# A change to a kernel

A Trainium2 kernel in raw Bass. Each change is traced through the code before it is run; then its result is given, and at the end why.

## The inputs

From the reference program:

~~~python
kernel_name = 'mk_seq_preln_d4_jaxref_r8_e7dad8'
~~~

The reference program's inputs, by name, type and shape:

~~~text
L0_attn_x: float32 [1, 2048, 128]
L0_attn_decay_logit: float32 [128]
L0_attn_W: float32 [128, 128]
L0_attn_b: float32 [128]
L0_attn_conv_w: float32 [128, 1, 5]
L0_attn_conv_b: float32 [128]
L0_ffn_gate_w: float32 [16, 128]
L0_ffn_w1: float32 [16, 128, 64]
L0_ffn_w3: float32 [16, 128, 64]
L0_ffn_w2: float32 [16, 64, 128]
L1_attn_W_qkv: float32 [128, 384]
L1_attn_ln_gamma: float32 [8]
L1_attn_ln_beta: float32 [8]
L1_attn_W_proj: float32 [128, 128]
L1_attn_b_proj: float32 [128]
L1_ffn_gate_w: float32 [16, 128]
L1_ffn_w_gate: float32 [16, 128, 64]
L1_ffn_w_up: float32 [16, 128, 64]
L1_ffn_w_down: float32 [16, 64, 128]
L1_ffn_ws_gate: float32 [128, 64]
L1_ffn_ws_up: float32 [128, 64]
L1_ffn_ws_down: float32 [64, 128]
L2_attn_W_qkva: float32 [384, 128]
L2_attn_gamma: float32 [128]
L2_ffn_Wg: float32 [128, 8]
L2_ffn_bg: float32 [8]
L2_ffn_W1: float32 [8, 128, 256]
L2_ffn_b1: float32 [8, 256]
L2_ffn_W2: float32 [8, 256, 128]
L2_ffn_b2: float32 [8, 128]
L3_attn_proj_mat: float32 [8, 128]
L3_attn_wq: float32 [128, 128]
L3_attn_bq: float32 [128]
L3_attn_wk: float32 [128, 128]
L3_attn_bk: float32 [128]
L3_attn_wv: float32 [128, 128]
L3_attn_bv: float32 [128]
L3_attn_wo: float32 [128, 128]
L3_attn_bo: float32 [128]
L3_attn_ln1_g: float32 [128]
L3_attn_ln1_b: float32 [128]
L3_attn_w1: float32 [128, 512]
L3_attn_b1: float32 [512]
L3_attn_w2: float32 [512, 128]
L3_attn_b2: float32 [128]
L3_attn_ln2_g: float32 [128]
L3_attn_ln2_b: float32 [128]
L3_ffn_W1: float32 [128, 512]
L3_ffn_b1: float32 [512]
L3_ffn_W2: float32 [512, 128]
L3_ffn_b2: float32 [128]
~~~

## The kernel

This version passes the check below. Parts that the changes do not touch are left out, as marked.

~~~python
from contextlib import ExitStack
import numpy as np
import concourse.bass as bass
from concourse import mybir
F32 = mybir.dt.float32
F32R = mybir.dt.float32r
BF16 = mybir.dt.bfloat16
U32 = mybir.dt.uint32
ALU = mybir.AluOpType
ACT = mybir.ActivationFunctionType
AX = mybir.AxisListType
P = 128
T = 2048
CH = 512
NC = T // CH
# ... lines 16 to 33 left out
RAW = [
    ("ident", 128), ("wt0", 128), ("mean_q", 32), ("mean_k", 32), ("spread_q", 128), ("spread_k", 128), ("wqk1", 256), ("proj", 128), ("iota", 16),
# ... lines 36 to 80 left out
PIECES = pieces()
# ... lines 82 to 88 left out
FFN0 = Ffn("ffn0", 1, 1, 16, 8, "w1_0", "w3_0", "w2_0", ACT.Silu, 4, 8)
FFN1 = Ffn("ffn1", 3, 3, 16, 9, "wg1", "wu1", "wd1", ACT.Silu, 2, 8, 1, 8)
FFN2 = Ffn("ffn2", 5, 5, 8, 16, "w1_2", None, "w2_2", ACT.Relu, 2, 8, 2)
FFN3 = Ffn("ffn3", 7, 7, 0, 4, "w1_3", None, "w2_3", ACT.Relu)
FFN4 = Ffn("ffn4", 8, 8, 0, 4, "fw1", None, "fw2", ACT.Relu)
FFNS = [FFN0, FFN1, FFN2, FFN3, FFN4]
_blk = _sp = _rt = 0
for _f in FFNS:
# ... lines 97 to 100 left out
    _f.lag = 5 if _f is FFN2 else 3
ROUTED = {f.norm: f for f in FFNS if f.experts}
def build(nc, x_in, w_split, w_exact, w_raw, out):
    with ExitStack() as ctx:
# ... lines 105 to 111 left out
        Z = sb("Z", [P, NC * TL, P])
# ... lines 113 to 120 left out
        XN = sb("XN", [P, TL, P])
# ... lines 122 to 138 left out
        GG, UU = (ctx.enter_context(nc.psum_tensor(name, [P, 2 * CH], F32)) for name in ("gate_banks", "up_banks"))
        G = [GG[:, 0:CH], GG[:, CH:2 * CH]]
        U = [UU[:, 0:CH], UU[:, CH:2 * CH]]
        SP = bank("spread_bank")
        Y = bank("y_bank")
        TN = bank("norm_bank")
        R = bank("route_bank")
# ... lines 146 to 181 left out
        def raw(name, a=0, n=None):
            o, w = RAW_AT[name]
            return WR[:, o + a:o + a + (w - a if n is None else n)]
        ident = raw("ident")
# ... lines 186 to 198 left out
        xn_ready_act = sem("xn_ready_act")
        fills_ready = sem("fills_ready")
        out_stored = sem("out_stored")
        dve_chain = sem("dve_chain")
# ... lines 203 to 206 left out
        xn_ready = sem("xn_ready")
# ... lines 208 to 210 left out
        xl_ready = sem("xl_ready")
# ... lines 212 to 262 left out
        scan_in = sem("scan_in")
# ... lines 264 to 278 left out
        kvf_ready = sem("kvf_ready")
# ... lines 280 to 304 left out
        ON_ACT = ((4, 2), (4, 3), (5, 0))
        def norm_bank(n, c):
            return R if count(n, c) >= count(7, 2) or (n, c) in ON_ACT else TN
        def act_normed(m):
            return NC - NORM_ON_ACT + sum(count(*q) < m for q in ON_ACT)
        def front_source(n):
            return Z if n == 7 else X
        def front_dve(v, chain, n, c, pos):
# ... lines 313 to 322 left out
            if pos == 0:
                if divmod(m - 1, NC) in ON_ACT:
# ... lines 325 to 330 left out
            if pos == 1 and (n, c) not in ON_ACT:
# ... lines 332 to 334 left out
                dst = (lambda j: Z[:, c * TL + j, :]) if n == 6 else (lambda j: XN[:, j, :])
                for j in range(TL):
                    i = nc.vector.tensor_scalar(dst(j), src[:, c * TL + j, :], mv[:, j, 0:1],
# ... lines 338 to 341 left out
                else:
                    i.then_inc(xn_ready, 1)
            if pos == 11 and n == 6:
# ... lines 345 to 348 left out
                i.then_inc(xn_ready, 1)
            if pos == 3:
                v.wait_ge(x32_ready, m + 1)
                if (n, c) not in ON_ACT:
                    nc.vector.tensor_copy(chunk(XH, c, PAD), X32[:, :]).then_inc(xh_ready, 1)
                v.wait_ge(xh_ready, m + 1)
                nc.vector.tensor_tensor(chunk(XL, c, PAD), X32[:, :], chunk(XH, c, PAD).bitcast(F32),
                                        ALU.subtract).then_inc(xl_ready, 1)
            f = ROUTED.get(n)
            if not f:
                return
            E, K = f.experts, f.topk
            r = f.router0 + c
            Rv = R[:, 0:TL * E].rearrange("p (t e) -> p t e", t=TL)
# ... lines 363 to 368 left out
            if pos == 5 and n != 3:
                v.wait_ge(logits_tok, r + 1)
                src = Rv
                if n == 5:
                    if c == 0:
                        chain(nc.vector.tensor_copy(bg_row, R[:, CH - 8:CH]))
# ... lines 375 to 412 left out
        def front_pool(g, chain, n, c, pos):
            m = count(n, c)
            sbase = m + max(0, m - count(6, 0)) if n <= 6 else m + NC
            if pos == 0 or pos == 1 and n == 6:
                g.wait_ge(stats_ready, sbase + pos + 1)
                if divmod(m - 1, NC) in ON_ACT:
                    g.wait_ge(xn_ready_act, act_normed(m))
                on_act = (n, c) in ON_ACT
# ... lines 421 to 431 left out
        def front_act(a, chain, n, c, pos):
            m = count(n, c)
            on_act = (n, c) in ON_ACT
            if pos == 1 and on_act:
# ... lines 436 to 440 left out
                i.then_inc(xn_ready_act, 1)
            if pos == 2:
                a.wait_ge(norm_turned, m + 1)
                if m:
                    a.wait_ge(xl_ready, m)
                if on_act:
                    nc.scalar.activation(chunk(XH, c, PAD), norm_bank(n, c)[:, :], ACT.Copy, scale=gam2 if n == 4 else 1.0)\
                        .then_inc(xh_ready, 1)
                if n == 4:
                    nc.scalar.activation(X32[:, :], norm_bank(n, c)[:, :], ACT.Copy, scale=gam2).then_inc(x32_ready, 1)
                elif n in (6, 7):
                    g_, b_ = ("g1_3", "e1_3") if n == 6 else ("g2_3", "e2_3")
                    nc.scalar.activation(X32[:, :], norm_bank(n, c)[:, :], ACT.Identity, scale=raw(g_), bias=raw(b_))\
                        .then_inc(x32_ready, 1)
                else:
                    nc.scalar.activation(X32[:, :], norm_bank(n, c)[:, :], ACT.Copy).then_inc(x32_ready, 1)
            f = ROUTED.get(n)
            if not f:
                return
            E = f.experts
            r = f.router0 + c
            if pos == 6:
                Rv = R[:, 0:TL * E].rearrange("p (t e) -> p t e", t=TL)
# ... lines 464 to 470 left out
            if pos == 10:
                a.wait_ge(weights_t, r + 1)
                nc.scalar.activation(SCT[:, bass.ds(c % 2 * CH, CH)], R[:, :], ACT.Copy)\
# ... lines 474 to 477 left out
        TN0 = [TN, G[0], G[1], U[0]]
# ... lines 479 to 501 left out
        def first_normalise(v, c):
# ... lines 503 to 506 left out
            i.then_inc(xn_ready, 1)
        def first_turn(pe, c):
            if c < NORM_ON_ACT:
                pe.wait_ge(xn_ready, c + 1)
            else:
                pe.wait_ge(xn_ready_act, c + 1 - NORM_ON_ACT)
            for j in range(TL):
                i = nc.tensor.transpose(TN0[c][:, j * P:(j + 1) * P], Z[:, c * TL + j, :], ident)
# ... lines 515 to 517 left out
        def first_normalise_act(a, c):
# ... lines 519 to 522 left out
            i.then_inc(xn_ready_act, 1)
# ... lines 524 to 533 left out
        def first_low(v, c):
            v.wait_ge(xh_ready, c + 1)
            nc.vector.tensor_tensor(chunk(XL, c, PAD), XF0[c], chunk(XH, c, PAD).bitcast(F32),
                                    ALU.subtract).then_inc(xl_ready, 1)
# ... lines 538 to 548 left out
        def piece_high_act(a, i):
            _, _, _, at_, _, n = PIECES[i]
            a.wait_ge(piece_loaded[i % STAGES], 16 * (i // STAGES + 1))
            nc.scalar.activation(WH[:, at_:at_ + n], STG[:, i % STAGES, 0:n], ACT.Copy).then_inc(piece_high, 1)
        def exact_piece_act(a, i):
            _, _, _, at_, _, n = PIECES[i]
# ... lines 555 to 557 left out
        def taps_act(a, chain):
            for k in range(TAPS):
                nc.scalar.activation(MADE[:, P * (1 + k):P * (2 + k)], ident, ACT.Copy, scale=raw("convw", k, 1))
# ... lines 561 to 577 left out
            nc.vector.tensor_tensor(WL[:, o:o + 2 * P], made, WH[:, o:o + 2 * P].bitcast(F32),
                                    ALU.subtract).then_inc(made_ready, 1)
        LATER_AT = {(1, 1): 0, (1, 4): 1, (2, 1): 2, (2, 4): 3, (3, 1): 4}
        WM32 = buf[11]
        def head_weights(g, chain):
            for row, dst in (("ln_g1", key_g), ("ln_b1", key_b)):
                i = nc.gpsimd.tensor_scalar(dst, raw("head_of_4"), raw(row), 1.0, ALU.mult, ALU.mult)
            chain(i)
        def phase_products(g, chain):
            for j in range(4):
                i = nc.gpsimd.tensor_scalar(WM32[:, j * P:(j + 1) * P], raw("proj"), raw("head_of_4", j, 1),
                                            1.0 / (float(np.sqrt(HD)) * 2.0 * float(np.pi)), ALU.mult, ALU.mult)
            chain(i)
        def phase_parts(g, chain, k):
            wm = WM[:, :, :].rearrange("p j m -> p (j m)")
            rows = slice(32 + 64 * k, 64 + 64 * k)
            if k == 0:
                chain(nc.gpsimd.tensor_scalar(wm, WM32, 1.0, 0.0, ALU.mult, ALU.add))
            else:
                g.wait_ge(hl_ready, block_no(FFN0, 2, 1) + 1)
            i = nc.gpsimd.tensor_tensor(wm[rows, :], WM32[rows, :], wm[rows, :].bitcast(F32), ALU.subtract)
            if k == 0:
                chain(i)
            else:
                i.then_inc(phase_weights, 1)
                g.wait_ge(phase_weights, 1)
        def negated_weights(g, chain):
            g.wait_ge(o_full, NU)
            for k in range(2):
                nc.gpsimd.memset(SHIFT[k], (1 - 2 * k) * ROUND / 32)
            nc.gpsimd.memset(ONES16, 1.0)
            nc.gpsimd.tensor_scalar(WMN[:, :], WM[:, :, :].rearrange("p j m -> p (j m)").bitcast(F32), -1.0, 0.0,
                                    ALU.mult, ALU.add).then_inc(phase_weights, 1)
        def clear_values(g, chain):
            chain(nc.gpsimd.memset(VBF[:, :], 0.0))
            for s_ in range(2):
                nc.gpsimd.memset(VB[64 * s_:64 * s_ + 64, :, :, :, s_, HD].rearrange("p i w q -> p (i w) q"), 1.0)                    .then_inc(values_cleared, 1)
# ... lines 615 to 627 stand in the diff
                    pe.wait_ge(weights_sb, FFN1.router0 + NC)
                elif norm_bank(n, c) is R:
                    pe.wait_ge(oq_read, NC)
                else:
# ... lines 632 to 637 stand in the diff
                i.then_inc(norm_turned, 1)
            f = ROUTED.get(n)
            if not f:
                return
# ... lines 642 to 653 stand in the diff
                    nc.tensor.matmul(R[:, CH - 8:CH], ones[:, :], diag[:, :], start=True, stop=True)
                for j in range(TL):
                    xh, xl = (t_[:, bass.ds(c * CH + PAD + j * P, P)] for t_ in (XH, XL))
                    dst = R[:, j * E:(j + 1) * E]
                    nc.tensor.matmul(dst, xh, gh, start=True, stop=False)
                    nc.tensor.matmul(dst, xl, gh, start=False, stop=False)
# ... lines 660 to 665 stand in the diff
                i.then_inc(weights_t, 1)
        def mm3(dst, w, x, start, stop):
            nc.tensor.matmul(dst, w[0], x[0], start=start, stop=False)
            nc.tensor.matmul(dst, w[0], x[1], start=False, stop=False)
            return nc.tensor.matmul(dst, w[1], x[0], start=False, stop=stop)
        def tail_source(t, c):
            return YS[c % 2] if t == 4 else YT
        def tail_pe(pe, t, c):
            n = count(t, c)
            pe.wait_ge(yt_ready, n + 1)
            if turned["here"]:
                pe.wait_ge(x32_ready, turned["here"])
            if n:
                pe.wait_ge(res_done, n)
            turned["tails"] += 1
            for j in range(TL):
                i = nc.tensor.transpose(TN[:, j * P:(j + 1) * P], tail_source(t, c)[:, j * P:(j + 1) * P], ident)
            i.then_inc(yt_turned, 1)
        def tail_dve(v, chain, t, c):
            n = count(t, c)
            v.wait_ge(yt_turned, n + 1)
            Yv = TN[:, :].rearrange("p (t d) -> p t d", t=TL)
            if t == 6:
                nc.vector.tensor_tensor(tiles(Z, c), tiles(Z, c), Yv, ALU.add).then_inc(res_done, 1)
            elif t == 7:
                chain(nc.vector.tensor_tensor(tiles(Z, c), tiles(Z, c), Yv, ALU.add))
                nc.vector.tensor_tensor(tiles(X, c), tiles(X, c), tiles(Z, c), ALU.add).then_inc(res_done, 1)
            else:
                nc.vector.tensor_tensor(tiles(X, c), tiles(X, c), Yv, ALU.add).then_inc(res_done, 1)
        def y_bank_free(pe, t, c):
            if count(t, c):
                pe.wait_ge(yt_ready, count(t, c))
        def yt_free(eng, t, c):
            if count(t, c):
                eng.wait_ge(yt_turned, count(t, c))
        def block_no(f, c, b):
            return f.block0 + f.blocks * c + b
# ... lines 703 to 709 left out
        SP2, Y2 = [SP[:, :], U[1]], [Y[:, :], U[0]]
        def deep_of(f):
            return f is FFN2
# ... lines 713 to 718 left out
        def spread_bank(f, c, b):
            return SP2[b // f.spread_every % 2] if deep_of(f) else SP[:, :]
        def sum_bank(f, c):
            return Y2[c % 2] if deep_of(f) else Y[:, :]
# ... lines 723 to 743 left out
        def late_start(f, c, b):
            return f in (FFN0, FFN2) and (c, b) == (0, 0)
        def hooks(f, c, b, hook, tail_late):
            if late_start(f, c, b) and f is FFN2:
                hook(LATE_NORM)
            for pos in STEPS_AT[f.blocks].get(b, ()):
# ... lines 750 to 767 left out
        def ffn_second(pe, f, c, b):
# ... lines 769 to 771 left out
            mm3(U[n % 2][:, :], wh(f.gate, b * P), (chunk(XH, c, PAD), chunk(XL, c, PAD)), True, True)\
# ... lines 773 to 784 left out
                    .then_inc(act_done, 1)
        def taken_early(f, c, b):
            return f is FFN1 and c == 0 and b < 2
        def ffn_pe(pe, f, c, hook):
            if c == 0 and f is FFN1:
                pe.wait_ge(o_copied, NU)
            elif c == 0:
                if f is FFN2:
                    pe.wait_ge(yt_ready, count(4, 3))
                else:
                    body_start(pe, f.tail, 0)
                ffn_weights(pe, f)
            pe.wait_ge(xl_ready, count(f.norm, c) + 1)
            def up(c, b):
                ffn_first(pe, f, c, b)
                if f.gate:
                    ffn_second(pe, f, c, b)
            def spread(c, b):
                if b == f.plain_block or b % f.spread_every:
                    return
                n = block_no(f, c, b)
                if b == 0:
                    pe.wait_ge(weights_sb, f.router0 + c + 1)
                if deep_of(f) and in_stage(f, c, b, 4):
                    pe.wait_ge(h_ready, n - 2)
                elif deep_of(f):
                    body_start(pe, f.tail, 0)
                elif in_stage(f, c, b, 1):
                    pe.wait_ge(h_ready, n)
                o = EXACT_AT["sel16"][0] + b // f.spread_every * P
                nc.tensor.matmul(spread_bank(f, c, b), WE[:, o:o + P], SCT[:, bass.ds(c % 2 * CH, CH)],
                                 start=True, stop=True).then_inc(spread_full, 1)
            def down(c, b):
                n = block_no(f, c, b)
                dst = sum_bank(f, c)
                if b == 0:
                    if not deep_of(f):
# ... lines 822 to 827 stand in the diff
                        nc.tensor.matmul(dst, bh, s, start=True, stop=False)
                        nc.tensor.matmul(dst, bl, s, start=False, stop=False)
                pe.wait_ge(hl_ready, n + 1)
                mm3(dst, wh(f.down, b * P), parts(f, n),
                    b == 0 and f.experts != 8, b == f.blocks - 1).then_inc(down_done, 1)
            for b in range(f.blocks):
                if not late_start(f, c, b - 1) and not taken_early(f, c, b):
                    up(c, b)
                if late_start(f, c, b):
                    up(c, 1)
                    if f is FFN0:
                        front_pe(pe, 1, 1, 2)
                    hook(LATE_ROUTE)
                for at_ in lagged(f, c, b, 1 if f.gate else 0):
                    spread(*at_)
                for at_ in lagged(f, c, b, f.lag):
                    down(*at_)
                    if f is FFN0 and at_ == (NC - 1, f.blocks - 3):
                        attn_scores(pe, 0)
                    if f is FFN1 and at_ == (NC - 1, f.blocks - 3):
                        scan_pe(pe, 0)
                    if f is FFN2 and at_ == (NC - 1, f.blocks - 4):
                        pe.wait_ge(phase_weights, 2)
                        pe.wait_ge(act_done, f.block0 + NC * f.blocks)
                        lin_phases(pe, 0)
                hooks(f, c, b, hook, 0)
        def ffn_act(a, chain, f, c, hook):
            if c == 0:
                if f is FFN2:
                    a.wait_ge(yt_ready, count(4, 0))
                elif f is FFN0:
                    body_start(a, f.tail, 0)
            def act(c, b):
                ffn_activate(a, f, c, b)
            def high(c, b):
                n = block_no(f, c, b)
                a.wait_ge(h_ready, n + 1)
# ... lines 865 to 885 left out
            if c == NC - 1:
                if f is FFN0:
                    nc.scalar.activation(early_tables[:, 0:1], zero, ACT.Exp)
                if f is FFN1:
                    scan_act(a, 0)
                if f is FFN2:
                    nc.scalar.activation(junk[:, 0:1], zero, ACT.Sin)
                result(c)
        def ffn_dve(v, chain, f, c, hook):
            if c == 0 and f is FFN1:
# ... lines 896 to 899 left out
            def gate(c, b):
# ... lines 901 to 905 left out
                nc.vector.tensor_tensor(MO[n % 2], AO[n % 2], U[n % 2][:, :], ALU.mult).then_inc(mul_done, 1)
# ... lines 907 to 920 left out
            for b in range(f.blocks):
                if f is FFN0 and (c, b) == (0, 1):
# ... lines 923 to 932 left out
                if (c, b) == (NC - 1, f.blocks - 1):
                    for k in (2, 1):
                        low(nc.vector, v, f, block_no(f, c, f.blocks - k))
                    if f is FFN2:
                        lin_abs(v, 0)
                hooks(f, c, b, hook, 1)
        def low(e_, eng, f, n):
            eng.wait_ge(hh_ready, n + 1)
            if e_ is nc.vector and n:
# ... lines 942 to 946 left out
        def ffn_pool(g, chain, f, c, hook, work):
            for b in range(f.blocks):
                part = LATER_AT.get((c, b), -1) if f is FFN0 else -1
# ... lines 950 to 957 left out
                if f is FFN2 and (c, b) == (0, 6):
# ... lines 959 to 963 left out
                if f is FFN0 and (c, b) == (NC - 1, 5):
# ... lines 965 to 967 left out
        def stage0_pe(pe, c, hook):
            if c == 0:
                pe.wait_ge(made_ready, 1)
            pe.wait_ge(xl_ready, c + 1)
            bank_, e = (Y, SP)[c % 2][:, :], c % 2
            if c >= 2:
                pe.wait_ge(yt_ready, c - 1)
            for k in range(TAPS):
                if k == PAD + 1 and c + 1 < NC:
                    if c < 2:
                        first_turn(pe, c + 2)
                    pe.wait_ge(xl_ready, c + 2)
                if c == NC - 1 and k == 3:
                    front_pe(pe, 1, 0, 2)
                mm3(bank_, wh("taps", k * P), (chunk(XH, c, k), chunk(XL, c, k)), k == 0, False)
            pe.wait_ge(s_low, c + 1)
            mm3(bank_, wh("wt0s"), (rbuf[e][:, :], rbuf[2 + e][:, :]), False, True).then_inc(y_full, 1)
        def stage0_act(a, chain, c, hook):
# ... lines 986 to 989 left out
            nc.scalar.activation(YT[:, :], (Y, SP)[c % 2][:, :], ACT.Identity, bias=bias0).then_inc(yt_ready, 1)
# ... lines 991 to 1007 left out
        UN = 2 * TL
        NU = NC * UN
# ... lines 1010 to 1016 left out
        KM = [B[:, 8:12, :], B[:, 4:8, :]]
# ... lines 1018 to 1033 left out
        def VQ(c):
            return Y if c else R
# ... lines 1036 to 1038 left out
        def attn_early_pe(pe, b):
# ... lines 1040 to 1042 left out
            for step in EARLY_AT.get(b, ()):
# ... lines 1044 to 1046 left out
        def attn_early_act(a, b):
            for step in EARLY_AT.get(b if b != 6 else -1, ()):
# ... lines 1049 to 1055 left out
        def attn_early_dve(v, b):
            if b == 2:
                attn_prepare_dve(v, 0, 2)
            for step in (4, 5):
                if step in EARLY_AT.get(b, ()):
                    attn_prepare_dve(v, 0, step)
        def attn_prepare_pe(pe, c, step):
            xs = (chunk(XH, c, PAD), chunk(XL, c, PAD))
            if step == 0:
                pe.wait_ge(xl_ready, count(2, c) + 1)
# ... lines 1066 to 1068 left out
                else:
                    pe.wait_ge(weights_sb, FFN0.router0 + NC)
                mm3(VQ(c)[:, :], wh("wqk1c", 0), xs, True, True).then_inc(qkv_full, 1)
            if step == 1:
# ... lines 1073 to 1076 left out
                mm3(R[:, :], wh("wqk1c", P), xs, True, True).then_inc(qkv_full, 1)
            if step == 2:
                pe.wait_ge(centred, 2 * c + 2)
                for j in range(TL):
                    for sq, name, at_ in ((sqq, "mean_q", 0), (sqk, "mean_k", NH)):
                        i = nc.tensor.matmul(R[:, j * GR + at_:j * GR + at_ + NH], sq[:, j * P:(j + 1) * P],
# ... lines 1083 to 1090 left out
            if step in (4, 5):
# ... lines 1092 to 1094 left out
                for j in range(TL):
                    i = nc.tensor.matmul(R[:, j * P:(j + 1) * P], (sqq, QN[c % 2])[step - 4][:, j * P:(j + 1) * P],
                                         ident, start=True, stop=True)
                i.then_inc(rstd_full, 1)
        def attn_values_pe(pe, c, half):
# ... lines 1100 to 1104 left out
            for w in range(4):
                i = nc.tensor.transpose(R[:, w * P:(w + 1) * P],
                                        VTD[:, 4 * half + w, :, :].rearrange("p s t -> p (s t)"), ident)
            i.then_inc(v_turned, 1)
        def attn_prepare_act(a, c, step):
            if step in (0, 1):
                src, sq, dst = ((VQ(c), sqq, qc), (R, sqk, kc))[step]
# ... lines 1112 to 1117 left out
                nc.scalar.activation(dst, src[:, :], ACT.Copy).then_inc(centred, 1)
            if step == 2:
                a.wait_ge(var_full, c + 1)
                nc.scalar.activation(sdev, R[:, 0:TL * GR], ACT.Sqrt, bias=epsv).then_inc(var_read, 1)
# ... lines 1122 to 1128 left out
        def attn_spread_act(a, c):
            a.wait_ge(rstd_qk, c + 1)
            if c >= 2:
                a.wait_ge(s_full, UN * (c - 1))
            for dst, at_ in ((sqq, NH), (QN[c % 2], 0)):
                nc.scalar.activation(dst.rearrange("p (t h d) -> p t h d", t=TL, d=HD),
                                     bcast(rstd.rearrange("p (t h) -> p t h", t=TL)[:, :, at_:at_ + NH].unsqueeze(3),
                                           [P, TL, NH, HD]), ACT.Copy).then_inc(rstd_wide, 1)
        def attn_values_act(a, c, half):
            a.wait_ge(v_turned, 2 * c + half + 1)
            a.wait_ge(values_cleared, 2)
            if c:
                a.wait_ge(o_full, UN * (c - 1) + 4 * half + 4)
            src = R[:, :].rearrange("p (x q h d) -> p x q h d", x=4, q=HU, h=2)
# ... lines 1143 to 1147 left out
        def attn_prepare_dve(v, c, step):
# ... lines 1149 to 1151 left out
            if step in (4, 5):
# ... lines 1153 to 1155 left out
                nc.vector.tensor_tensor(x, x, R[:, :], ALU.mult).then_inc(qk_read, 1)
            if step == 5:
                v.wait_ge(qk_read, 2 * c + 2)
                if c >= 2:
                    v.wait_ge(s_full, UN * (c - 1))
                nc.vector.tensor_scalar(QN[c % 2], qc, raw("ln_g1"), raw("ln_b1"), ALU.mult, ALU.add)\
                    .then_inc(qk_ready, 1)
        def attn_keys(eng, c):
# ... lines 1164 to 1166 left out
            if c >= 2:
                eng.wait_ge(s_full, UN * (c - 1))
            elif c == 1:
                eng.wait_ge(yt_ready, count(2, 0))
            for j in ((0, 1) if eng is nc.scalar else (2, 3)):
                dst = KM[c % 2][:, j, :]
                if eng is nc.scalar:
                    i = eng.activation(dst, kc, ACT.Identity, scale=key_g[:, j:j + 1], bias=key_b[:, j:j + 1])
                else:
                    i = eng.tensor_scalar(dst, kc, key_g[:, j:j + 1], key_b[:, j:j + 1], ALU.mult, ALU.add)
            i.then_inc(keys_act if eng is nc.scalar else keys_pool, 1)
        def attn_turn_out(pe, M):
            pe.wait_ge(o_copied, M + 1)
            for k in range(2):
                rows = slice(64 * k, 64 * k + 64)
                i = nc.tensor.transpose(SBW[:, k, out_cols(M)], OT[M % 2][rows, :], ident[rows, rows])
            i.then_inc(o_turned, 1)
        def attn_scores(pe, N):
            if N >= NU:
                return
            u, c, i_ = N % 2, N // UN, N % UN // 2
            if N % UN == 0:
                pe.wait_ge(keys_act, c + 1)
                pe.wait_ge(keys_pool, c + 1)
                pe.wait_ge(qk_ready, c + 1)
            if N:
                pe.wait_ge(s_read, N)
            else:
                pe.wait_ge(act_done, NC * FFN0.blocks)
            if N > LAG:
                pe.wait_ge(o_read, N - LAG)
            if N >= LAG:
                attn_turn_out(pe, N - LAG)
            for w in range(2):
                tok = slice(i_ * P + w * WIN, i_ * P + (w + 1) * WIN)
                for k in range(2):
                    rows = slice(32 * (2 * u + k), 32 * (2 * u + k) + 32)
                    i = nc.tensor.matmul(SB2[w * WIN:(w + 1) * WIN, k, :], QN[c % 2][rows, tok],
                                         KM[c % 2][rows, :, tok], start=True, stop=True)
            i.then_inc(s_full, 1)
        def attn_pe(pe, c, hook):
            def turn(N):
                u = N % 2
                if N >= 2:
# ... lines 1211 to 1216 stand in the diff
                i.then_inc(p_turned, 1)
            def weigh(N):
                tile, u = N // 2, N % 2
                pe.wait_ge(pt_ready, N + 1)
                if N % (UN // 2) == 0:
                    pe.wait_ge(v_placed, N // (UN // 2) + 1)
                if N:
                    pe.wait_ge(o_copied, N)
                for w in range(2):
                    for q in range(4):
                        at_ = q * P + w * WIN
                        i = nc.tensor.matmul(SP[32 * q:32 * q + 2 * (HD + 1), u * P + w * WIN:u * P + (w + 1) * WIN],
                                             VB[:, tile % TL, w, 4 * u + q, :, :].rearrange("p h d -> p (h d)"),
                                             PT[u][:, at_:at_ + WIN], start=True, stop=True)
                i.then_inc(o_full, 1)
            nxt = c + 1 < NC
            for n in range(UN):
                N = c * UN + n
                if n == UN - 1 and c:
                    hook(-1)
                attn_scores(pe, N + 1)
                turn(N)
                if N:
                    weigh(N - 1)
                if n == 0:
                    attn_values_pe(pe, c, 1)
                    if c == 0:
                        hook(-1)
                if nxt:
                    for step in PREPARE_AT.get(n, ()):
                        attn_prepare_pe(pe, c + 1, step)
                if n == 3 and c:
                    attn_turn_pe(pe, c - 1)
                if n == 5 and c:
                    attn_project_pe(pe, c - 1)
                attn_hooks(n, hook)
                if n == 7 and nxt:
                    attn_values_pe(pe, c + 1, 0)
            if not nxt:
# ... lines 1256 to 1261 left out
                pe.wait_ge(xl_ready, count(FFN1.norm, 0) + 1)
# ... lines 1263 to 1275 left out
        def attn_hooks(n, hook):
            for pos in {0: (0,), 1: (4,), 2: (1, 5), 3: (2, 6), 4: (7,), 5: (3, 8), 6: (9,)}.get(n, ()):
                hook(pos)
        def attn_turn_pe(pe, c):
            pe.wait_ge(o_read, (c + 1) * UN)
            if c + 2 < NC:
                pe.wait_ge(v_copied, c + 3)
            for j in range(TL):
                i = nc.tensor.transpose(Y[:, j * P:(j + 1) * P], AT[c % 2][:, j * P:(j + 1) * P], ident)
            i.then_inc(a_turned, 1)
        def attn_project_pe(pe, c):
            pe.wait_ge(piece_ready, READY_AT["wproj"])
            pe.wait_ge(al_ready, c + 1)
            mm3(Y[:, :], wh("wproj"), (rbuf[0][:, :], rbuf[1][:, :]), True, True).then_inc(y_full, 1)
        def attn_out_act(a, c):
# ... lines 1291 to 1293 left out
            nc.scalar.activation(A32w, Y[:, :], ACT.Copy).then_inc(a32_ready, 1)
        def attn_project_act(a, c):
            yt_free(a, 2, c)
            a.wait_ge(y_full, count_y(2, c) + 1)
            nc.scalar.activation(YT[:, :], Y[:, :], ACT.Identity, bias=raw("bproj")).then_inc(yt_ready, 1)
# ... lines 1299 to 1308 left out
        def attn_act(a, chain, c, hook):
# ... lines 1310 to 1313 left out
            def evac(N):
                u = N % 2
                a.wait_ge(p_turned, N + 1)
                if N < 2:
                    a.wait_ge(h_ready, NC * FFN0.blocks)
                else:
                    a.wait_ge(o_full, N - 1)
                nc.scalar.activation(PT[u], U[u], ACT.Copy).then_inc(pt_ready, 1)
            def copy_out(N):
# ... lines 1323 to 1326 left out
                nc.scalar.activation(OT[u], SP[:, u * P:(u + 1) * P], ACT.Copy).then_inc(o_copied, 1)
            for n in range(UN):
                N = c * UN + n
# ... lines 1330 to 1338 left out
                if nxt:
                    for step in COPY_AT.get(n, ()):
# ... lines 1341 to 1362 left out
        def attn_dve(v, chain, c, hook):
# ... lines 1364 to 1379 left out
            for n in range(UN):
                N = c * UN + n
# ... lines 1382 to 1389 left out
                                        bcast(amax_.unsqueeze(3), [P, 2, KG, WIN]), ALU.subtract).then_inc(s_read, 1)
                if N >= LAG:
                    finish(N - LAG)
                if nxt and n == 4:
                    attn_prepare_dve(v, c + 1, 2)
                if nxt and n == 5:
                    attn_prepare_dve(v, c + 1, 4)
                if nxt and n == 6:
                    attn_prepare_dve(v, c + 1, 5)
                if n == 1 and c == 0:
                    hook(-1)
                attn_hooks(n, hook)
                if n == UN - 1 and c:
                    hook(-1)
            if not nxt:
                for M in range(NU - LAG, NU):
                    finish(M)
        def attn_pool(g, chain, c, hook, work):
            for n in range(UN):
                if n == 5:
                    attn_keys(nc.gpsimd, c + 1)
                attn_hooks(n, hook)
                if n == 4 and c:
                    attn_project_pool(g, c - 1)
                if n % 2 and n > 1:
                    work()
            if c == NC - 1:
                attn_project_pool(g, c)
        SB = [(U[0], G[1], G[0]), (U[1], SP, Y)]
        SIG, HS, YS = [buf[7], buf[8]], [buf[9], buf[10]], [buf[11], YT[:, :]]
        junk = VEC[:, 18:20]
        early_tables = VEC[:, 20:22]
        def scan_pe(pe, c):
            if c == 0:
                pe.wait_ge(act_done, FFN1.block0 + NC * FFN1.blocks)
                pe.wait_ge(mul_done, FFN1.block0 + NC * FFN1.blocks)
                pe.wait_ge(piece_ready, READY_AT["wqkva"])
# ... lines 1427 to 1432 stand in the diff
        def scan_act(a, c):
            if c == 0:
                nc.scalar.activation(junk[:, 0:1], zero, ACT.Sigmoid)
            if c >= 2:
                a.wait_ge(yt_ready, count(4, c - 1))
            a.wait_ge(scan_in, 3 * c + 1)
            nc.scalar.activation(SIG[c % 2], SB[c % 2][0][:, :], ACT.Sigmoid).then_inc(sig_ready, 1)
        def scan_dve(v, chain, c):
            v.wait_ge(sig_ready, c + 1)
            v.wait_ge(scan_in, 3 * c + 2)
            chain(nc.vector.tensor_tensor_scan(HS[c % 2], SIG[c % 2], SB[c % 2][1][:, :],
                                               0.0 if c == 0 else HS[(c - 1) % 2][:, CH - 1:CH], ALU.mult, ALU.add))
        def scan_out(v, c):
            v.wait_ge(scan_in, 3 * c + 3)
            v.wait_ge(yt_turned, count(4, c) - 1)
            if c == 0:
                v.wait_ge(yt_ready, count(4, 0))
            nc.vector.tensor_tensor(YS[c % 2], HS[c % 2], SB[c % 2][2][:, :], ALU.mult).then_inc(yt_ready, 1)
        def gated_pe(pe):
            tail_pe(pe, 3, 3)
            scan_pe(pe, 1)
            tail_pe(pe, 4, 0)
            front_pe(pe, 4, 2, 2)
            scan_pe(pe, 2)
            front_pe(pe, 4, 3, 2)
            tail_pe(pe, 4, 1)
            front_pe(pe, 5, 0, 2)
            scan_pe(pe, 3)
            tail_pe(pe, 4, 2)
            front_pe(pe, 5, 0, 4)
        def gated_act(a):
            scan_act(a, 1)
            front_act(a, None, 4, 2, 1)
            front_act(a, None, 4, 2, 2)
            front_act(a, None, 4, 3, 1)
            scan_act(a, 2)
            front_act(a, None, 4, 3, 2)
# ... lines 1470 to 1504 left out
        TB = [GG, UU]
        def PB(cp):
            return Y if cp else R
        TURNED = [Y, TN]
        KVB = [SP, R]
        OB = [SP, R]
# ... lines 1511 to 1518 left out
        KS = [[t_[:, k:k + CH] for t_ in wh("keys_parts", 0, 2 * CH) for k in (0, CH)],
# ... lines 1520 to 1524 left out
        def lin_proj_pe(pe, cp, s_):
# ... lines 1526 to 1528 left out
            if s_ == 0:
                pe.wait_ge(xl_ready, count(6, c) + 1)
            if k:
                pe.wait_ge(proj_sb, k)
            else:
                pe.wait_ge(weights_sb, FFN2.router0 + NC)
# ... lines 1535 to 1542 left out
        def lin_turn_pe(pe, cp):
            k = proj_no(cp, VSTEP)
            pe.wait_ge(proj_sb, k + 1)
            for j in range(TL):
                i = nc.tensor.transpose(PB(cp)[:, j * P:(j + 1) * P], VT3[:, j * P:(j + 1) * P], ident)
# ... lines 1548 to 1566 left out
        def lin_split(e_, g, cp, s_):
# ... lines 1568 to 1572 left out
            dst, lo = KS[cp % 2][s_], slice(P // 2, P)
            if cp:
                nc.gpsimd.tensor_scalar(dst, P32[s_ % 2], 1.0, 0.0, ALU.mult, ALU.add).then_inc(ks_high, 1)
            else:
                nc.vector.tensor_copy(dst, P32[s_ % 2]).then_inc(ks_high, 1)
            g.wait_ge(ks_high, 4 * cp + s_ + 1)
            e_.tensor_tensor(dst[lo, :], P32[s_ % 2][lo, :], dst[lo, :].bitcast(F32), ALU.subtract)\
# ... lines 1580 to 1584 left out
        def lin_phases(pe, p):
# ... lines 1586 to 1598 left out
            def phases(w, first, last):
                for k, (q, i_, g_) in enumerate(lin_units(p)):
                    dst = TB[p % 2][:, k * CH:(k + 1) * CH]
                    if cp < NC:
                        i = nc.tensor.matmul(dst, KS[cp % 2][g_][:, i_ * P:(i_ + 1) * P], w, start=first, stop=last)
                    else:
                        i = nc.tensor.matmul(dst, w[:, i_ * P:(i_ + 1) * P], KS[cp % 2][g_], start=first, stop=last)
# ... lines 1606 to 1672 left out
        def lin_pool(g, cp, hook):
# ... lines 1674 to 1676 left out
            for n in range(UP):
                if n == 1 and cp > NC:
                    project_pool(g, cp - NC - 1)
                if lin_projects(cp + 1, n - 1) is not None:
                    lin_split(nc.gpsimd, g, cp + 1, lin_projects(cp + 1, n - 1))
                lin_hooks(n, hook, 1, {0: (0,), 1: (1,)})
            if cp == 2 * NC - 1:
                project_pool(g, NC - 1)
        def lin_projects(cp, n):
            s_ = n - (1 if cp <= NC else 0)
            return s_ if cp < 2 * NC and 0 <= s_ < (5 if cp < NC else 4) else None
        def lin_copies(cp, n):
            return lin_projects(cp, 0) if cp == NC + 1 and n == 0 else lin_projects(cp, n - 1) if n and (cp, n) != (NC + 1, 1) else None
        def lin_early_pe(pe, b):
            if b == 0:
                pe.wait_ge(piece_ready, READY_AT["wo3"])
            if b % 2 == 0 and 2 <= b <= 10:
                lin_proj_pe(pe, 0, b // 2 - 1)
            if b == 12:
                lin_turn_pe(pe, 0)
        def lin_early_act(a, b):
            if b == 2:
                a.wait_ge(piece_ready, len(PIECES))
            if b % 2 == 0 and 2 <= b <= 10:
                lin_proj_act(a, 0, b // 2 - 1)
            if b == 12:
                lin_turn_act(a, 0)
        def lin_early_dve(v, b):
            if b % 2 == 1 and 3 <= b <= 9:
                lin_split(nc.vector, v, 0, (b - 3) // 2)
        def lin_hooks(n, hook, tail_at, steps):
            if n == tail_at:
                hook(-1)
            for pos in steps.get(n, ()):
                hook(pos)
        def lin_pe(pe, cp, hook):
            if cp == 0:
                body_start(pe, 6, 0)
                lin_phases(pe, 1)
            for n in range(UP):
                p = UP * cp + n
                lin_phases(pe, p + 2)
# ... lines 1719 to 1728 stand in the diff
                    i.then_inc(kv_turned, 1)
                if n == 7 and cp + 1 < NC:
                    lin_turn_pe(pe, cp + 1)
                if p == PALL - 1:
                    for k in range(2):
                        ring_up(pe, k)
                lin_use(pe, p)
                if n == 4 and cp > NC:
                    project_pe(pe, cp - NC - 1)
                if cp < NC:
                    lin_hooks(n, hook, 1 if cp == 0 else 3, {2: (2,)})
                else:
                    lin_hooks(n, hook, 5, {3: (2,)})
        def lin_act(a, cp, hook):
            if cp == 0:
                body_start(a, 6, 0)
            for n in range(UP):
                p = UP * cp + n
                lin_sin(a, p)
                if n and lin_copies(cp + 1, n) is not None:
                    lin_proj_act(a, cp + 1, lin_copies(cp + 1, n))
                lin_cos(a, p)
                if n == 0 and lin_copies(cp + 1, n) is not None:
                    lin_proj_act(a, cp + 1, lin_copies(cp + 1, n))
                if cp == NC and n == 0:
                    a.wait_ge(pair_used, NC * UP)
                    for s_ in range(2):
                        i = nc.scalar.activation(V4[:, s_, :], KVB[s_][:, :], ACT.Copy, scale=1.0 / P)
                    i.then_inc(kvf_ready, 1)
                if n == 0 and cp > NC:
                    output_act(a, cp - NC - 1)
                if n == 5 and cp > NC:
                    project_act(a, cp - NC - 1)
                if n == 7 and cp + 1 < NC:
                    lin_turn_act(a, cp + 1)
                lin_hooks(n, hook, 3, {3: (2,)} if cp < NC else {4: (2,)})
            if cp == 2 * NC - 1:
                output_act(a, NC - 1)
        def lin_dve(v, chain, cp, hook):
            if cp == 0:
                body_start(v, 6, 0)
            for n in range(UP):
                p = UP * cp + n
                if p:
                    lin_abs(v, p)
                if cp == NC and n == 2:
                    v.wait_ge(kv_turned, 1)
                    v.wait_ge(kvt_cleared, 1)
                    for s_ in range(2):
                        for j in range(4):
                            at_ = lambda ap2: ap2.rearrange("p (g k d) -> p g k d", g=4, d=HD)[:, :, j, :]
                            i = nc.vector.tensor_copy(at_(KVT[:, s_, j, :]), at_(TURNED[s_][:, j * P:(j + 1) * P]))
                    i.then_inc(kv_ready, 1)
                if cp < NC:
                    lin_hooks(n, hook, 2 if cp == 0 else 4, {0: (0,), 1: (1,), 2: (11,), 6: (3,)})
                else:
                    lin_hooks(n, hook, 7, {0: (0,), 2: (1,), 6: (3,)})
        def output_act(a, c):
            a.wait_ge(pair_used, UP * (NC + c + 1))
            if c == 0:
                a.wait_ge(vt_turned, NC)
            else:
                a.wait_ge(ol_ready, c)
            nc.scalar.activation(A32[:, :], OB[c % 2][:, :], ACT.Copy).then_inc(oq_read, 1)
# ... lines 1793 to 1798 stand in the diff
            yt_free(a, 6, c)
            a.wait_ge(y_full, count_y(6, c) + 1)
            nc.scalar.activation(YT[:, :], Y[:, :], ACT.Identity, bias=raw("bo")).then_inc(yt_ready, 1)
        def project_pool(g, c):
            g.wait_ge(oq_read, c + 1)
            if c:
                g.wait_ge(y_full, count_y(6, c))
            nc.gpsimd.tensor_scalar(rbuf[0][:, :], A32[:, :], 1.0, 0.0, ALU.mult, ALU.add).then_inc(oh_ready, 1)
            g.wait_ge(oh_ready, c + 1)
            nc.gpsimd.tensor_tensor(rbuf[1][:, :], A32[:, :], rbuf[0][:, :].bitcast(F32), ALU.subtract)\
                .then_inc(ol_ready, 1)
        DEEP, RB4 = 4, 4
        UPD = [G[0], G[1], U[0], U[1]]
        AOD = [buf[0], buf[1], buf[2], buf[3]]
        HID = [SCT[:, 0:CH], SCT[:, CH:2 * CH], rbuf[2][:, :], rbuf[3][:, :]]
        LOD = [WE[:, 0:CH], WE[:, CH:2 * CH], rbuf[0][:, :], rbuf[1][:, :]]
        YD = [SP, Y]
        SLOTS = 2 * NC
        RING = SLOTS * RB4
        def ring_of(j):
            return (FFN3, FFN4)[j // NC], j % NC
        def ring_front(j):
            return divmod(count(7, 2) + j, NC) if count(7, 2) + j < count(9, 0) else None
        def ring_tail(j):
            return divmod(count(6, NC - 1) + j, NC)
        def ring_low_on_pool(k):
            return k % RB4 == 3 and k // RB4 < SLOTS - 2
        def ring_up(pe, k):
            j, b = divmod(k, RB4)
            f, c = ring_of(j)
            n = FFN3.block0 + k
            if b == 0:
                pe.wait_ge(piece_ready, READY_AT[f.up])
                pe.wait_ge(piece_ready, READY_AT[f.down])
                pe.wait_ge(xl_ready, count(f.norm, c) + 1)
            if k < DEEP:
                if k < 2:
# ... lines 1836 to 1929 left out
        STAGES_ = [
            ("stage0", 0, 0), (FFN0, 1, 1), ("attn", 2, 2), (FFN1, 3, 3), ("scan", 4, 4), (FFN2, 5, 5),
            ("keys", None, 6), ("queries", 6, None), ("ring3", 7, 7), ("ring4", 8, 8),
        ]
        def slots():
            bodies = [(body, t, n, c) for body, t, n in STAGES_ for c in range(NC)]
            fronts = [(n, c) if n else None for _, _, n, c in bodies] + [None, None]
            tails = []
            for k, (body, t, n, c) in enumerate(bodies):
                tail = tails.pop() if tails else None
                if t is not None:
# ... lines 1941 to 1950 left out
        def walk(which, eng, chain, do_front, do_tail):
            for body, c, tail, norm, route in slots():
# ... lines 1953 to 1960 left out
                def hook(pos):
# ... lines 1962 to 1964 left out
                    elif pos >= EARLY:
                        if body in (FFN0, FFN2):
                            early = (attn_early_pe, attn_early_act, attn_early_dve) if body is FFN0 else \
# ... lines 1968 to 1993 left out
        def _(sp):
# ... lines 1995 to 1999 left out
            for i, (_, kind, _, _, col, n) in enumerate(PIECES):
# ... lines 2001 to 2010 left out
        def _(g):
            chain = Chain(g, pool_chain)
            state = [0]
            def first_pieces(c):
                for i in range(*FIRST_LOWS[c]):
                    _, _, _, at_, _, n = PIECES[i]
# ... lines 2017 to 2025 left out
            def work(limit):
# ... lines 2027 to 2030 left out
                _, kind, _, at_, _, n = PIECES[i]
# ... lines 2032 to 2049 left out
            for body, c, tail, norm, route in slots():
# ... lines 2051 to 2053 left out
                limit = {"stage0": 0, FFN0: 1, "attn": 2, FFN1: 2, "scan": 2, FFN2: 3}.get(body, 3)
# ... lines 2055 to 2074 left out
        def _(a):
# ... lines 2076 to 2097 left out
        def _(v):
# ... lines 2099 to 2127 left out
            nc.vector.tensor_scalar(diag, ident[:, 0:8], raw("bg2"), None, ALU.mult).then_inc(diagonal_ready, 1)
# ... lines 2129 to 2132 left out
        def _(pe):
# ... lines 2134 to 2138 left out
def kernel(**inputs):
# ... lines 2140 to 2183 left out
    w["ident"] = np.eye(P, dtype=np.float32)
# ... lines 2185 to 2197 left out
    arrays = {
# ... lines 2199 to 2201 left out
        "in_w_raw": pack([n for n, _ in RAW], RAW),
# ... lines 2203 to 2210 left out
~~~

## The check

Each version is built for the chip and then run in the instruction-level simulator with its race detector on. The run must end, and the outputs must be finite and agree with the reference within bounds. A version can fail by a data race, a semaphore race, a deadlock, NaN or inf, wrong values, a read of memory that it has not written, or a refusal by the build. The simulator fills memory that was never written with NaN and refuses most reads of bytes that still belong to an earlier tile. The race detector takes semaphore waits and drains, with what follows from them, as order. Queue order serves between TensorE's matmuls and transposes, except in the row-tile case below; on another engine it does not order a compute instruction's write after an earlier compute instruction's read, whatever the distance. It also counts as data races, when nothing orders them, two engines on one PSUM bank and 32-partition quadrant, reads included; two matmuls from different row tiles of one tiling mode into one bank and quadrant; and two Pool instructions in which different Q7 cores both read or both write the same 16 partitions, the cores being counted from each operand's start partition. A wait on an engine's compute instruction covers its earlier compute instructions. Most reads of SBUF or PSUM bytes last written under another tensor's name are refused, padding included.

## Change 1, to the kernel above

~~~diff
--- before.py
+++ after.py
@@ -615,13 +615,12 @@
                 g.wait_ge(values_cleared, s_ + 1)
         def shift_count(n, c):
             return {1: 0, 5: NC}[n] + c
+        def busy_turns(bank_, n):
+            for _ in range(n):
+                nc.tensor.transpose(bank_, ident, ident)
         def front_pe(pe, n, c, pos):
             m = count(n, c)
             if pos == 2:
-                if (n, c) in ON_ACT:
-                    pe.wait_ge(xn_ready_act, act_normed(m) + 1)
-                else:
-                    pe.wait_ge(xn_ready, m + 1 - act_normed(m))
                 if m:
                     pe.wait_ge(x32_ready, m)
                 if (n, c) in ON_ACT:
@@ -632,6 +631,11 @@
                     if turned["tails"]:
                         pe.wait_ge(res_done, turned["tails"])
                     turned["here"] = m + 1
+                busy_turns(norm_bank(n, c)[:, 0:P], {(5, 0): 16, (7, 2): 20}.get((n, c), 0))
+                if (n, c) in ON_ACT:
+                    pe.wait_ge(xn_ready_act, act_normed(m) + 1)
+                else:
+                    pe.wait_ge(xn_ready, m + 1 - act_normed(m))
                 turned["norms"] += 1
                 for j in range(TL):
                     i = nc.tensor.transpose(norm_bank(n, c)[:, j * P:(j + 1) * P], XN[:, j, :], ident)
@@ -642,12 +646,14 @@
             E = f.experts
             r = f.router0 + c
             if pos == 4:
-                pe.wait_ge(xl_ready, m + 1)
                 if n == 3 and c == 0:
                     pe.wait_ge(v_placed, 2 * NC)
                 pe.wait_ge(piece_ready, READY_AT[f"gate{(n - 1) // 2}"])
                 if r:
                     pe.wait_ge(weights_sb, r)
+                if (n, c) == (1, 1):
+                    busy_turns(R[:, P:2 * P], 14)
+                pe.wait_ge(xl_ready, m + 1)
                 gh, gl = wh(f"gate{(n - 1) // 2}", 0, E)
                 if n == 5 and c == 0:
                     pe.wait_ge(diagonal_ready, 1)
@@ -660,6 +666,8 @@
                     i = nc.tensor.matmul(dst, xh, gl, start=False, stop=True)
                 i.then_inc(logits_tok, 1)
             if pos == 10:
+                if c == 0:
+                    busy_turns((U[0] if n == 5 else SP)[:, 0:P], {1: 7, 5: 27}.get(n, 0))
                 pe.wait_ge(weights_tok, r + 1)
                 for j in range(TL):
                     i = nc.tensor.transpose(R[:, j * P:(j + 1) * P], SC2[:, j, :], ident)
@@ -822,6 +830,8 @@
                         y_bank_free(pe, f.tail, c)
                     elif c > 1:
                         pe.wait_ge(yt_ready, count(f.tail, c - 1))
+                    if c == 0 and f is not FFN0:
+                        busy_turns(dst[:, 0:P], 14 if f is FFN2 else 7)
                     if f.experts == 8:
                         s = SCT[:, bass.ds(c % 2 * CH, CH)]
                         bh, bl = wh("b2_2")
@@ -1211,6 +1221,8 @@
                     pe.wait_ge(pt_ready, N - 1)
                 else:
                     pe.wait_ge(mul_done, NC * FFN0.blocks)
+                if N >= 2 and N % UN in (0, 4):
+                    busy_turns(U[u][:, 0:P], 14 if N % UN else 6)
                 pe.wait_ge(p_ready, N + 1)
                 for q in range(4):
                     i = nc.tensor.transpose(U[u][:, q * P:(q + 1) * P], PRB[u][:, q * P:(q + 1) * P], ident)
@@ -1427,6 +1439,8 @@
             else:
                 pe.wait_ge(yt_ready, count(4, c - 1))
             xs = (chunk(XH, c, PAD), chunk(XL, c, PAD))
+            if c == 2:
+                busy_turns(SB[0][2][:, 0:P], 15)
             pe.wait_ge(xl_ready, count(4, c) + 1)
             for k in range(3):
                 mm3(SB[c % 2][k][:, :], wh("wqkva", (2 - k) * P), xs, True, True).then_inc(scan_in, 1)
@@ -1719,10 +1733,11 @@
                 if lin_projects(cp + 1, n) is not None:
                     lin_proj_pe(pe, cp + 1, lin_projects(cp + 1, n))
                 if cp == NC and n == 0:
-                    pe.wait_ge(kvf_ready, 1)
                     pe.wait_ge(proj_sb, proj_no(NC, 4))
                     pe.wait_ge(x32_ready, turned["norms"])
                     pe.wait_ge(res_done, turned["tails"])
+                    busy_turns(TURNED[1][:, 0:P], 12)
+                    pe.wait_ge(kvf_ready, 1)
                     for s_ in range(2):
                         for j in range(4):
                             i = nc.tensor.transpose(TURNED[s_][:, j * P:(j + 1) * P], V4[:, s_, j * P:(j + 1) * P], ident)
@@ -1793,6 +1808,8 @@
         def project_pe(pe, c):
             y_bank_free(pe, 6, c)
             pe.wait_ge(proj_sb, proj_no(min(NC + 2 + c, 2 * NC - 1), 3) + 1)
+            if c == NC - 1:
+                busy_turns(Y[:, 0:P], 8)
             pe.wait_ge(ol_ready, c + 1)
             mm3(Y[:, :], wh("wo3"), (rbuf[0][:, :], rbuf[1][:, :]), True, True).then_inc(y_full, 1)
         def project_act(a, c):
~~~

### Trace

1. The hunks in order.
- New `busy_turns`: n fp32 PE transposes of `ident` into a given 128-column slice, with no increment. In `front_pe` pos 2, the `xn_ready`/`xn_ready_act` wait moves below the bank waits, with 16 turns for (5,0) and 20 for (7,2) in `norm_bank`.
- pos 4: the `xl_ready` wait moves down; 14 turns into `R[:, P:2 * P]` for (1,1).
- pos 10, c = 0: 7 turns into SP (n = 1) or 27 into U[0] (n = 5).
- `down`, c = 0, b = 0: turns into `dst` for FFN1 (7) and FFN2 (14).
- `turn`: 6 or 14 turns into U[u].
- `scan_pe` c = 2: 15 turns into `SB[0][2]` = G[0].
- `lin_pe` cp = NC: the `kvf_ready` wait moves down; 12 turns into TN.
- `project_pe` c = 3: 8 turns into Y.

2. Operand legality. `nc.tensor.transpose(bank_, ident, ident)` has a 128×128 fp32 SBUF source and a 128×128 PSUM target inside one 2 KiB bank. `ident` is the slice that `first_turn` already uses, so it is loaded. Every call covers all 128 rows, so there are no separate row tiles. Matmuls start and finish in program order, by the Trainium skill's TensorE page, so overwriting by the following real writes is safe. Nothing reads the filler. The remaining question everywhere is whether another engine may still be reading the bank, which would be a collision.

3. pos 2, (5,0). The bank is R, since (5,0) is in `ON_ACT`. m = 20. `x32_ready >= 20` says that the X32 copy of (4,3) has finished. In `front_act` the XH copy from the same bank comes before it on ScalarE, so both reads of R for (4,2) and (4,3) are covered. `weights_sb` at `FFN1.router0 + NC` covers the SCT copy of the last FFN1 routing. The logits reads, on ScalarE for n = 3, come before `weights_tok`, then the PE turn, then that copy. The moved `xn_ready_act` wait guards XN, and the filler does not read XN. The real transposes still follow that wait.

4. pos 2, (7,2). The bank is R through `count(n, c) >= count(7, 2)`. The wait is `oq_read >= 4`, incremented by `output_act`, whose c = 1 and c = 3 copies read `OB[1]` = R. The fourth increment covers the c = 3 read. `KVB[1]` = R and `PB(0)` = R were read earlier on ScalarE, before that copy. It closes. For the other fronts the dictionary gives 0, and only the order of consecutive waits on one queue changes, so no new cycle forms.

5. pos 4, (1,1). r = `router0 + 1`, and `weights_sb >= r` precedes the turns. ScalarE's `SCT` copy from R for c = 0 is then complete, and DVE's reads for c = 0 lie upstream of it. Does the delayed `xl_ready` protect R? It concerns XH/XL, which the filler does not read. `norm_bank(1, 1)` is TN. Logits occupy columns 0–63 and start later with `start=True`, so no open group is broken.

6. pos 10, n = 1: SP. The earlier reader is ScalarE in `stage0_act`, for c = 1 and c = 3. Can (1,0) pos 10 be issued before c = 3 is read? `ffn_pe` at c = 0 runs `body_start(pe, f.tail, 0)` before `up`, and `hook(LATE_ROUTE)` comes after. The body of `body_start` is left out. Its use agrees with a wait for `yt_ready` of the preceding stage, which would cover SP, because `stage0_act` reads SP in the very instruction that increments it. The hook's mapping is left out also. `late_start` and the placement point to that hook for (1,0).

7. pos 10, n = 5: U[0]. Here SP might still belong to scan c = 3, whose banks are `(U[1], SP, Y)`, and U[0] is not among them. U[0] was last read by ScalarE's SIG for scan c = 2. `ffn_pe` waits `yt_ready` at `count(4, 3)` = 19, which means that `scan_out` for c = 2 has run; it follows `sig_ready` through the scan. FFN2 has no gate, so `ffn_second` does not use U. U[0] is `Y2[1]`, first used by c = 1. No group is open on it.

8. `down`. FFN1, c = 0: `dst` is Y, and `y_bank_free(pe, 3, 0)` waits `yt_ready >= 12`. The twelfth increment is `attn_project_act` for c = 3, which reads Y; earlier Y reads (`VQ`, `attn_out_act`) are on the same ScalarE. The turns come ahead of `hl_ready`, which guards only operands. FFN2, c = 0: neither branch waits here. Y was read by DVE's `scan_out` for c = 3. `spread(0, 0)` runs five lags earlier on PE and calls `body_start(pe, f.tail, 0)`, since block 0 cannot have a predecessor four blocks back. The original bias matmul wrote Y at this same point with no later wait among the printed lines, so the passing version's order already has to hold for it. The following `start=True` resets the group.

9. `turn`. `UN` = 8, so filler runs at N = 4, 8, …, 28. At N = 4, u = 0, and `pt_ready >= 3` covers evac(2), the last reader of U[0]. At N = 28, `pt_ready >= 27` covers evac(26). The turns sit below that wait. `p_ready` guards only the PRB source.

10. `scan_pe`, c = 2. The `else` branch waits `yt_ready >= count(4, 1)` = 17, so `scan_out` for c = 0, the DVE reader of G[0], is done. FFN1's reads of G ended under the c = 0 `act_done` wait.

11. `lin_pe`. Does dropping `kvf_ready` from in front of the filler expose TN? `res_done >= turned["tails"]` covers the DVE tail reads. `x32_ready >= turned["norms"]` covers the norm copies; the counter's initial value is left out. Independently, `lin_proj_pe` for cp = 3 waited `xl_ready` at `count(6, 3) + 1`, and DVE's subtract follows `x32_ready`, so ScalarE's read of TN for (6,3) was already over. `kvf_ready` itself guards V4 and is still ahead of the real transposes.

12. `project_pe`, c = 3. `y_bank_free` gives `yt_ready >= 27`, the read for (6,2). The `proj_sb` wait takes cp = min(9, 7) = 7, step 3, plus 1, so the last projection copied from `PB(7)` = Y is done. DVE's read of `TURNED[0]` = Y is much earlier, before cp = 5 reused Y. `ol_ready` guards only `rbuf`.

13. Weighing. No increment or count changes, so semaphore order and progress stand. Every filler write follows the wait that frees its bank. The riskiest is SP at pos 10 for n = 1, closed by `body_start(pe, f.tail, 0)` at FFN0's start, whose body is not printed. The forecast is a pass.

Verdict before the run: it passes the check (chance of passing: 87 in 100).

### Result

The version passed the check.

## Why change 1 passed

A near version failed with a data race:

~~~text
PsumBankConflict: PSUM bank conflict (core 0): PE WRITE(spread_bank) and the earlier DVE READ(spread_bank) both use PSUM bank 4, partitions 0-31, and nothing orders them: the earlier instruction is DVE instruction #779 and engine PE is only synchronized with DVE instructions through #778.
[cut]
~~~

From that version to this one:

~~~diff
--- before.py
+++ after.py
@@ -668,5 +668,5 @@
             if pos == 10:
                 if c == 0:
-                    busy_turns(SP[:, 0:P], {1: 7, 5: 27}.get(n, 0))
+                    busy_turns((U[0] if n == 5 else SP)[:, 0:P], {1: 7, 5: 27}.get(n, 0))
                 pe.wait_ge(weights_tok, r + 1)
                 for j in range(TL):
@@ -1737,5 +1737,5 @@
                     pe.wait_ge(x32_ready, turned["norms"])
                     pe.wait_ge(res_done, turned["tails"])
-                    busy_turns(TURNED[0][:, 0:P], 12)
+                    busy_turns(TURNED[1][:, 0:P], 12)
                     pe.wait_ge(kvf_ready, 1)
                     for s_ in range(2):
~~~

The weakest place is the filler at `pos == 10`, issued before `pe.wait_ge(weights_tok, r + 1)`. It needs a bank that every engine has left. For n = 5 the change picks `U[0]`. Its last printed reader is the sigmoid of scan 2. `pe.wait_ge(yt_ready, count(4, 3))` covers `scan_out` of chunk 2, which follows that sigmoid through `sig_ready`.

The near version wrote `SP`, which is `SB[1][1]`, read by DVE's `tensor_tensor_scan` in chunk 3. The message names a PE write against DVE #779 on `spread_bank`, with PE ordered only through #778. Likely #779 is that scan. The PSUM page says such a collision raises an error and corrupts reads, so message and page agree.

The second edit likely matters too, though it was not run alone. `lin_proj_pe(pe, 5, 0)` is issued just before the kv block, and `PB(5)` is `Y`. ScalarE copies that projection before it increments `kvf_ready`, so filler in `TURNED[0]` ahead of that wait likely meets the copy. `TURNED[1]` is `TN`, freed by the `x32_ready` and `res_done` waits.

For n = 1, `SP` rests on `body_start` and the hook mapping, both left out.

On a chip. No chip run of this version is shown, and a pass in the simulator leaves that open.

The trace in hindsight. Step 7 decided it: `SP` may still belong to scan 3, while `U[0]` is behind `yt_ready` 19. Step 12 is false in "before cp = 5 reused Y": `lin_projects(5, 0)` returns 0, so at cp = NC, n = 0 that projection is issued before the kv transposes; its bank, by `PB`, is `Y`. The later reads still precede `project_pe` for c = 3. Steps 6 and 8 rest on the left-out `body_start`, step 6 also on the hook mapping, and step 11 on the start of `turned` and on `lin_proj_pe`'s left-out head. The pass settles those doubts for the simulator.

To carry over. When dummy matmuls are moved ahead of a wait, find the last reader of their target PSUM bank on every other engine, and check that a wait still in front covers it; the delayed wait may have protected the bank as well as its operand.
